# A change to a kernel

A Trainium2 kernel in raw Bass. Each change is traced through the code before it is run; then its result is given, and at the end why.

## The inputs

From the reference program:

~~~python
kernel_name = 'mk_early_fusion_d1_tok_img256_r4_e97e09'
~~~

The reference program's inputs, by name, type and shape:

~~~text
x: float32 [32, 1, 224, 224]
txt: float32 [32, 32, 64]
L0_tok_W: float32 [64, 64]
L0_tok_b: float32 [64]
L0_attn_Wq: float32 [64, 64]
L0_attn_bq: float32 [64]
L0_attn_Wk: float32 [64, 64]
L0_attn_bk: float32 [64]
L0_attn_Wv: float32 [64, 64]
L0_attn_bv: float32 [64]
L0_ffn_router_w1: float32 [64, 32]
L0_ffn_router_b1: float32 [32]
L0_ffn_router_w2: float32 [32, 6]
L0_ffn_router_b2: float32 [6]
L0_ffn_expert_w1: float32 [6, 64, 64]
L0_ffn_expert_b1: float32 [6, 64]
L0_ffn_expert_w2: float32 [6, 64, 64]
L0_ffn_expert_b2: float32 [6, 64]
L0_ffn_expert_w3: float32 [6, 64, 64]
L0_ffn_expert_b3: float32 [6, 64]
~~~

## The kernel

This version passes the check below. Parts that the changes do not touch are left out, as marked.

~~~python
from contextlib import ExitStack
import concourse.bass as bass
from concourse import mybir
F32 = mybir.dt.float32
F32R = mybir.dt.float32r
ALU = mybir.AluOpType
ACT = mybir.ActivationFunctionType
AX = mybir.AxisListType
P = 128
BATCH = 32
D = 64
IMG = 224
PATCH = 8
SIDE = IMG // PATCH
WP2 = SIDE // 4
HROW = IMG // 2
TXT = 32
NIMG = SIDE * SIDE // 2
TOK = SIDE * SIDE + TXT
HALF = TOK // 2
ROWS = 102
TT = HALF // ROWS
G = 2 * TT
NT = -(-TOK // P)
E_ = 6
RH = 32
PAIRS = E_ // 2
CHUNKS = 2 * PAIRS
EPS = 1e-5
SCALE = D ** -0.5
BIG = 3.0e38
RING = 3
LAG = dict(X=0, E=1, A=2, B=3, P=4, T=5, F=6)
DEPTH = max(LAG.values())
WORK = 5
def width(t):
    return min(P, TOK - P * t)
def score_tiles(j):
    return ((0,), (1,), (2,), (3, 4), (5,), (6,), ())[j]
def bank_users(j):
    out = []
    if j < CHUNKS:
        out += [("F", "hidden1", j)]
    out += [("B", "scores_t", j, 0), ("B", "scores_t", j, 1)]
    if j < CHUNKS:
        out += [("F", "spread", j), ("F", "hidden2", j)]
    if j == 0:
        out += [("E", "embed"), ("P", "attn", 0), ("P", "attn", 1)]
    out += [("A", "scores", t, h) for t in score_tiles(j) for h in (0, 1)]
    out += {
        0: [],
        1: [("E", "tokens"), ("T", "router", 0), ("T", "router", 1)],
        2: [("X", "patches"), ("T", "logits")],
        3: [("A", "values")],
        4: [("P", "norm2", 0), ("P", "norm2", 1), ("E", "norm1", 0), ("E", "norm1", 1)],
        5: [("E", "query", 0), ("E", "query", 1)],
        6: [("A", "shifted", 0), ("A", "shifted", 1), ("T", "weights", 0), ("T", "weights", 1),
            ("F", "back")],
    }[j]
    return out
class Use:
    def __init__(self, bank, filled, drained, step):
        self.bank, self.filled_at, self.drained_at, self.step = bank, filled, drained, step
    def filled(self):
        return self.filled_at + self.step.turn * self.step.filled_per_turn
    def drained(self):
        return self.drained_at + self.step.turn * self.step.drained_per_turn[self.bank]
    def read(self):
        return self.drained() + 1
class Step:
    def __init__(self, at, turn=0):
        self.at, self.turn = at, turn
    def runs(self, stage):
        return 0 <= self.at - LAG[stage] < BATCH
    def ring(self, stage):
        return (self.at - LAG[stage]) % RING
    def image(self, stage):
        return self.at - LAG[stage] + RING * self.turn
    def has(self, stage, back):
        return self.at - LAG[stage] - back >= 0
    def count(self, stage, each, part=None, back=0):
        b = self.at - LAG[stage] - back
        return b * each + (each if part is None else part) + self.turn * (RING * each)
    def ring_dma(self, stage, back=0):
        return 16 * ((self.at - LAG[stage] - back) // RING + 1) + self.turn * 16
FIRST_LOOPED = DEPTH + 1
TURNS = (BATCH - FIRST_LOOPED) // RING
AFTER_LOOP = FIRST_LOOPED + TURNS * RING
LAST = BATCH + DEPTH
def plan():
    uses, filled, drained = {}, 0, [0] * WORK
    in_step = [name for j in range(NT) for name in bank_users(j)]
    def walk(steps):
        nonlocal filled
        for s in steps:
            at = (s - FIRST_LOOPED) % RING * len(in_step)
            for n, (stage, *name) in enumerate(in_step):
                if Step(s).runs(stage):
                    bank = (at + n) % WORK
                    uses[s, tuple(name)] = (bank, filled + 1, drained[bank])
                    filled += 1
                    drained[bank] += 1
    walk(range(FIRST_LOOPED))
    before, were = filled, list(drained)
# ... lines 105 to 110 left out
    walk(range(AFTER_LOOP, LAST))
    return uses, per_turn, drained_per_turn
USES, FILLED_PER_TURN, DRAINED_PER_TURN = plan()
Step.filled_per_turn = FILLED_PER_TURN
Step.drained_per_turn = DRAINED_PER_TURN
def use(step, *name):
    return Use(*USES[step.at, name], step)
def last_use(step, *name):
    if step.at != AFTER_LOOP and step.at != FIRST_LOOPED:
        return Use(*USES[step.at - 1, name], step)
    turns = 1 if step.at == FIRST_LOOPED else 1 - TURNS
    at = FIRST_LOOPED + RING - 1
    bank, filled, drained = USES[at, name]
    return Use(bank, filled - turns * FILLED_PER_TURN, drained - turns * DRAINED_PER_TURN[bank], step)
for _name in (("query", 1), ("shifted", 1), ("weights", 1), ("norm2", 1), ("values",)):
    _u = last_use(Step(FIRST_LOOPED), *_name)
    assert (_u.bank, _u.filled_at, _u.drained_at) == USES[FIRST_LOOPED - 1, _name]
def run_steps(eng, body):
    for s in range(FIRST_LOOPED):
        body(Step(s))
    with eng.Fori(0, TURNS) as turn:
        for u in range(RING):
            body(Step(FIRST_LOOPED + u, turn))
    for s in range(AFTER_LOOP, LAST):
        body(Step(s))
def encoder_kernel(nc, x, txt, tok_W, tok_b, Wq, bq, Wk, bk, Wv, bv, r_w1, r_b1, r_w2, r_b2,
                   e_w1, e_b1, e_w2, e_b2, e_w3, e_b3, out):
    ctx = ExitStack()
    with ctx:
        def sb(name, shape, dt=F32):
            return ctx.enter_context(nc.sbuf_tensor(name, shape, dt))
        def sem(name):
            return ctx.enter_context(nc.semaphore(name))
        work = [ctx.enter_context(nc.psum_tensor(f"work{k}", [P, 512], F32)) for k in range(WORK)]
        ps_attn = ctx.enter_context(nc.psum_tensor("ps_attn", [P, 2, 512], F32))
        ps_moe = ctx.enter_context(nc.psum_tensor("ps_moe", [P, 512], F32))
# ... lines 147 to 155 left out
        NF = 2 * D + 2 * RH + E_ * D
        QC, VC, RC, EC = 0, D, 2 * D, 2 * D + 2 * RH
# ... lines 158 to 187 left out
        sq = {k: sb(f"sq{k}", [ROWS, G * D]) for k in (1, 2)}
        xn = {k: sb(f"xn{k}", [ROWS, G, 2 * D]) for k in (1, 2)}
        pair1 = sb("pair1", [P, RING, TOK], F32R)
        pair2 = sb("pair2", [P, RING, TOK], F32R)
        query_hi = sb("query_hi", [P, RING, TOK], F32R)
        values = sb("values", [P, RING, NT, D + 1])
        row_max = sb("row_max", [P, NT, 2])
        minus_max = sb("minus_max", [P, NT])
        max_diag = sb("max_diag", [P, TOK], F32R)
        shifted = [sb("shifted_hi", [P, RING, TOK], F32R), sb("shifted_lo", [P, RING, TOK], F32R)]
        probs = sb("probs", [P, 3, TOK])
        attn_t = sb("attn_t", [D + 1, TOK])
# ... lines 200 to 233 left out
        filled = sem("filled")
        drained = [sem(f"drained{k}") for k in range(WORK)]
        by_patch_ready = sem("by_patch_ready")
        patches_ready = sem("patches_ready")
        total_ready = {k: sem(f"total_ready{k}") for k in (1, 2)}
        norm_step = {k: sem(f"norm_step{k}") for k in (1, 2)}
        var_step = {k: sem(f"var_step{k}") for k in (1, 2)}
        hi1_ready = sem("hi1_ready")
        hi2_ready = sem("hi2_ready")
        max_ready = sem("max_ready")
        diag_ready = sem("diag_ready")
        shifted_hi = sem("shifted_hi")
# ... lines 246 to 255 left out
        EXPO_AT, GAP_AT, WEIGHTS_AT, ROUTE = 14, 17, 22, 25
        N_LOADS = 33
        N_CONSTS = 16 + E_
        N_PREP = 20
        block = ctx.enter_context(nc.Block())
        def groups(ap):
            return ap.rearrange("p (g d) -> p g d", d=D)
        def wide(stat_ap, n=D):
            return stat_ap.unsqueeze(2).broadcast_to([ROWS, G, n])
        def wait_read(eng, u):
            eng.wait_ge(drained[u.bank], u.read())
        @block.sync
        def _(sp):
            def load(dst, src):
                sp.dma_start(dst, src).then_inc(weights_loaded, 16)
# ... lines 271 to 292 left out
            def load_image(S):
                if S.has("X", RING):
                    sp.wait_ge(by_patch_ready, S.count("X", 1, back=RING))
                    sp.wait_ge(patches_ready, S.count("X", 1, back=RING))
                b = S.image("X")
                k = S.ring("X")
                rows = x[b, 0].rearrange("(r p) w -> r p w", p=PATCH)
                for h in range(2):
                    sp.dma_start(pixels[h * SIDE:(h + 1) * SIDE, k, :].rearrange("r (p w) -> r p w", p=PATCH),
                                 rows[:, :, h * HROW:(h + 1) * HROW]).then_inc(pixels_loaded[k], 16)
                sp.dma_start(text[:, k, :], txt[b].rearrange("(r p) d -> r (p d)", p=2)
                             ).then_inc(text_loaded[k], 16)
            def body(S):
                if S.runs("X"):
                    load_image(S)
                if S.runs("F"):
                    b = S.image("F")
                    k = S.ring("F")
                    wait_read(sp, use(S, "back"))
                    sp.dma_start(out[b].rearrange("(t r p) d -> r t (p d)", t=TT, r=ROWS),
                                 result[:, k, :].rearrange("r (t q) -> r t q", t=TT)
                                 ).then_inc(stored[k], 16)
# ... lines 315 to 318 left out
        def _(pool):
# ... lines 320 to 350 left out
            def norm(S, stage, k, x_ap):
                step = norm_step[k]
                total, mean = stat[k][:2]
                pool.wait_ge(total_ready[k], S.count(stage, 1))
                if S.has(stage, 1):
                    pool.wait_ge(var_step[k], S.count(stage, 2, 1, back=1))
                pool.tensor_tensor(mean[:, :], total[:, :], one_of_d[0:ROWS, :], ALU.mult).then_inc(step, 1)
                pool.wait_ge(step, S.count(stage, 5, 1))
                pool.tensor_tensor(groups(xc[k][:, :]), groups(x_ap), wide(mean[:, :]), ALU.subtract
                                   ).then_inc(step, 1)
                pool.wait_ge(step, S.count(stage, 5, 2))
                pool.tensor_tensor(sq[k][:, :], xc[k][:, :], xc[k][:, :], ALU.mult).then_inc(step, 1)
            def norm_end(S, stage, k):
                step = norm_step[k]
                _, _, _, var, rstd = stat[k]
                pool.wait_ge(var_step[k], S.count(stage, 2))
                pool.tensor_tensor(rstd[:, :], var[:, :], minus_half[0:ROWS, :], ALU.pow).then_inc(step, 1)
                pool.wait_ge(step, S.count(stage, 5, 4))
                if S.has(stage, 1):
                    pool.wait_ge({1: hi1_ready, 2: hi2_ready}[k], S.count(stage, 2, back=1))
                both = [ROWS, G, 2, D]
                pool.tensor_tensor(xn[k][:, :, :].rearrange("p g (k d) -> p g k d", k=2),
                                   groups(xc[k][:, :]).unsqueeze(2).broadcast_to(both),
                                   rstd[:, :].unsqueeze(2).unsqueeze(3).broadcast_to(both), ALU.mult
# ... lines 375 to 381 left out
                            if t == 0 and S.has("A", 1):
                                pool.wait_ge(shifted_hi, S.count("A", 2, back=1))
                            pool.tensor_tensor(max_diag[0:n, t * P:t * P + n], ident[0:n, 0:n],
                                               minus_max[0:n, t:t + 1].broadcast_to([n, n]), ALU.mult
                                               ).then_inc(diag_ready, 1)
                    if j == 0 and S.runs("P"):
                        for i in range(2):
                            wait_read(pool, use(S, "attn", i))
                        pool.tensor_tensor(h2[:, S.ring("P"), :], attn[:, :], h1[:, S.ring("P"), :],
                                           ALU.add).then_inc(h2_ready, 1)
                    if j == 1 and S.runs("P"):
                        norm(S, "P", 2, h2[:, S.ring("P"), :])
                    if j == 2:
                        if S.runs("E"):
                            norm(S, "E", 1, h1[:, S.ring("E"), :])
                        if S.runs("P"):
                            norm_end(S, "P", 2)
                    if j == 3 and S.runs("E"):
                        norm_end(S, "E", 1)
            run_steps(pool, body)
        @block.tensor
        def _(pe):
            pe.wait_ge(weights_loaded, 16 * N_LOADS)
            pe.wait_ge(consts_made, N_CONSTS)
            pe.transpose(ps_moe[:, 0:D], raw_tok[:, :], ident[0:D, 0:D])
            pe.matmul(ps_moe[0:D, P:2 * P], raw_first[:, QC:QC + D], center[:, :], start=True, stop=True)
            pe.matmul(ps_moe[0:D, 2 * P:3 * P], raw_k[:, :], center[:, :], start=True, stop=True)
            pe.matmul(ps_attn[:, 0, 0:EC], center[:, :], raw_first[:, 0:EC], start=True, stop=True)
            pe.matmul(ps_attn[:, 1, 0:NF - EC], center[:, :], raw_first[:, EC:NF], start=True, stop=True
                      ).then_inc(prep_filled, 1)
            pe.wait_ge(prep_copied, 4)
            pe.matmul(work[0][:, 0:P], query_t[:, :], key_t[:, :], start=True, stop=True
                      ).then_inc(prep_filled, 1)
            pe.wait_ge(prep_copied, N_PREP)
            def take(S, *name, after=()):
                u = use(S, *name)
                least = {u.bank: u.drained()} if u.drained_at > 0 else {}
                for v in after:
                    if v.bank != u.bank or v.drained_at + 1 > u.drained_at:
                        least[v.bank] = v.read()
                for bank, count in least.items():
                    pe.wait_ge(drained[bank], count)
                return work[u.bank]
            def two_passes(dst, w, c, n, rhs):
                pe.matmul(dst, w[0][:, c:c + n], rhs, start=True, stop=False)
                return pe.matmul(dst, w[1][:, c:c + n], rhs, start=False, stop=True)
            def attend(S, t):
                n = width(t)
                for h in range(2):
                    wait_read(pe, use(S, "scores_t", t, h))
                    if t == 0 and S.has("B", 1):
                        pe.wait_ge(attn_copied, S.count("B", 2, h + 1, back=1))
                    pe.matmul(ps_attn[0:D + 1, h, 0:HALF], values[0:n, S.ring("B"), t, :],
                              probs[0:n, t % 3, h * HALF:(h + 1) * HALF],
                              start=(t == 0), stop=(t == NT - 1)).then_inc(attended, 1)
            def experts_out(S, c):
                h, q = divmod(c, PAIRS)
                wait_read(pe, use(S, "spread", c))
                if q == 0 and (h == 1 or S.has("F", 1)):
                    pe.wait_ge(moe_copied, S.count("F", 2, h, back=0))
                pe.matmul(ps_moe[0:D, 0:HALF], w3[:, q, :], scaled[:, c % 2, :], start=(q == 0), stop=False)
                if q == PAIRS - 1:
                    pe.matmul(ps_moe[0:D, 0:HALF], b3[:, :],
                              weights_t[:, S.ring("F"), h * HALF:(h + 1) * HALF],
                              start=False, stop=True).then_inc(chunk_done, 1)
            def body(S):
                for j in range(NT):
                    h, q = divmod(j, PAIRS)
                    cols = slice(h * HALF, (h + 1) * HALF)
                    if j < CHUNKS and S.runs("F"):
                        bank = take(S, "hidden1", j)
                        two_passes(bank[:, 0:HALF], first_w, EC + q * P, P, pair2[:, S.ring("F"), cols]
                                   ).then_inc(filled, 1)
                    if S.runs("B"):
                        n, k = width(j), S.ring("B")
                        for half in range(2):
                            bank = take(S, "scores_t", j, half,
                                        after=[last_use(S, "shifted", half), last_use(S, "values")]
                                        if j == 0 else [])
                            for part in range(2):
                                mm = pe.matmul(bank[0:n, 0:HALF], pair1[:, k, j * P:j * P + n],
                                               shifted[part][:, k, half * HALF:(half + 1) * HALF],
                                               start=(part == 0), stop=(part == 1))
                            mm.then_inc(filled, 1)
                    if j >= 1 and S.runs("F"):
                        experts_out(S, j - 1)
                    if j < CHUNKS and S.runs("F"):
                        bank = take(S, "spread", j, after=[last_use(S, "weights", h)])
                        pe.matmul(bank[:, 0:HALF], pick[:, q * P:(q + 1) * P],
                                  weights_t[:, S.ring("F"), cols], start=True, stop=True
# ... lines 472 to 491 left out
                    if S.runs("A"):
                        k = S.ring("A")
                        for t in score_tiles(j):
                            n = width(t)
                            for h in range(2):
                                bank = take(S, "scores", t, h,
                                            after=[last_use(S, "query", 0), last_use(S, "query", 1)]
                                            if (t, h) == (0, 0) else [])
                                pe.matmul(bank[0:n, 0:HALF], query_hi[:, k, t * P:t * P + n],
                                          pair1[:, k, h * HALF:(h + 1) * HALF],
                                          start=True, stop=True).then_inc(filled, 1)
                    if j == 1 and S.runs("E"):
# ... lines 504 to 508 left out
                    if j == 1 and S.runs("T"):
                        k = S.ring("T")
                        for h in range(2):
                            bank = take(S, "router", h, after=[last_use(S, "norm2", h)])
                            two_passes(bank[0:2 * RH, 0:HALF], first_w, RC, 2 * RH,
                                       pair2[:, k, h * HALF:(h + 1) * HALF]).then_inc(filled, 1)
                    if j == 2 and S.runs("X"):
                        k = S.ring("X")
                        pe.wait_ge(by_patch_ready, S.count("X", 1))
                        pe.wait_ge(text_loaded[k], S.ring_dma("X"))
                        bank = take(S, "patches")
                        n = 2 * SIDE
                        pe.matmul(bank[:, 0:n], by_patch[:, 0:P], ident[0:n, 0:n], start=True, stop=True)
                        for w in range(1, WP2):
                            pe.transpose(bank[:, w * n:(w + 1) * n], by_patch[:, w * P:(w + 1) * P],
                                         ident[0:n, 0:n])
                        pe.transpose(bank[:, NIMG:HALF], text[:, k, :], ident[0:TXT // 2, 0:TXT // 2]
                                     ).then_inc(filled, 1)
                    if j == 2 and S.runs("T"):
                        bank = take(S, "logits", after=[use(S, "router", 0), use(S, "router", 1)])
                        for g in range(G):
                            mm = pe.matmul(bank[0:ROWS, g * 2 * E_:(g + 1) * 2 * E_],
                                           routed[:, g * ROWS:(g + 1) * ROWS], router2[:, :],
                                           start=True, stop=True)
                        mm.then_inc(filled, 1)
                    if j == 3 and S.runs("A"):
                        k = S.ring("A")
                        bank = take(S, "values")
                        for t in range(NT):
                            n = width(t)
                            for part in range(2):
                                mm = pe.matmul(bank[0:n, t * D:(t + 1) * D],
                                               pair1[:, k, t * P:t * P + n],
                                               first_w[part][:, VC:VC + D],
                                               start=(part == 0), stop=(part == 1))
                        mm.then_inc(filled, 1)
                    if j == 4 and S.runs("P"):
                        pe.wait_ge(norm_step[2], S.count("P", 5))
                        turn_tokens(S, "norm2", xn[2])
                    if j == 4 and S.runs("E"):
                        pe.wait_ge(norm_step[1], S.count("E", 5))
                        turn_tokens(S, "norm1", xn[1])
                    if j == 5 and S.runs("E"):
                        k = S.ring("E")
                        for h in range(2):
                            bank = take(S, "query", h, after=[use(S, "norm1", h)])
                            two_passes(bank[:, 0:HALF], score_w, 0, P, pair1[:, k, h * HALF:(h + 1) * HALF]
                                       ).then_inc(filled, 1)
                    if j == 6:
                        if S.runs("A"):
                            k = S.ring("A")
                            pe.wait_ge(diag_ready, S.count("A", NT))
                            for h in range(2):
                                cols = slice(h * HALF, (h + 1) * HALF)
                                bank = take(S, "shifted", h)
                                for part in range(2):
                                    pe.matmul(bank[:, 0:HALF], score_w[part][:, :], pair1[:, k, cols],
                                              start=(part == 0), stop=False)
                                pe.matmul(bank[:, 0:HALF], ones_r[:, :], max_diag[:, cols],
                                          start=False, stop=True).then_inc(filled, 1)
                        if S.runs("B"):
                            attend(S, NT - 1)
                        if S.runs("T"):
                            pe.wait_ge(route_step, S.count("T", ROUTE))
                            for i in range(2):
                                bank = take(S, "weights", i)
                                for g in range(G // 2):
                                    mm = pe.transpose(bank[0:4 * E_, g * ROWS:(g + 1) * ROWS],
                                                      wts_pair[:, i * (G // 2) + g, :],
                                                      ident[0:ROWS, 0:ROWS])
                                mm.then_inc(filled, 1)
                        if S.runs("F"):
                            pe.wait_ge(moe_copied, S.count("F", 2))
                            bank = take(S, "back")
                            pe.matmul(bank[0:ROWS, 0:D], moe_t[:, 0:ROWS], ident[0:D, 0:D],
                                      start=True, stop=True)
                            for g in range(1, G):
                                mm = pe.transpose(bank[0:ROWS, g * D:(g + 1) * D],
                                                  moe_t[:, g * ROWS:(g + 1) * ROWS], ident[0:D, 0:D])
                            mm.then_inc(filled, 1)
            def turn_tokens(S, name, src):
                for i in range(2):
                    bank = take(S, name, i)
                    for g in range(G // 2):
                        mm = pe.transpose(bank[:, g * ROWS:(g + 1) * ROWS], src[:, i * (G // 2) + g, :],
                                          ident[0:ROWS, 0:ROWS])
                    mm.then_inc(filled, 1)
            run_steps(pe, body)
        @block.scalar
        def _(act):
            act.wait_ge(weights_loaded, 16 * N_LOADS)
            def body(S):
                for j in range(NT):
# ... lines 602 to 614 left out
                    if S.runs("F"):
                        if j in (PAIRS, NT - 1):
                            h = 0 if j == PAIRS else 1
                            act.wait_ge(chunk_done, S.count("F", 2, h + 1))
                            act.activation(moe_t[:, h * HALF:(h + 1) * HALF], ps_moe[0:D, 0:HALF], ACT.Copy
# ... lines 620 to 624 left out
                                           bias=b2[:, j % PAIRS:j % PAIRS + 1]
                                           ).then_inc(drained[u.bank], 1)
                    if j == 4 and S.runs("T"):
                        act.wait_ge(route_step, S.count("T", ROUTE, EXPO_AT))
                        act.activation(expo[:, :, :], expo[:, :, :], ACT.Exp).then_inc(expo_ready, 1)
                    if j == 5 and S.runs("T"):
                        act.wait_ge(route_step, S.count("T", ROUTE, GAP_AT))
                        act.activation(gap_exp[:, :], gap[:, :], ACT.Exp).then_inc(gap_ready, 1)
                    if j == 0 and S.runs("E"):
                        u = use(S, "embed")
                        act.wait_ge(filled, u.filled())
                        act.activation(embed_t[:, 0:NIMG], work[u.bank][:, 0:NIMG], ACT.Identity,
                                       bias=tok_bias[:, :]).then_inc(drained[u.bank], 1)
                    if j == 1 and S.runs("E"):
                        u = use(S, "tokens")
                        act.wait_ge(filled, u.filled())
                        if S.has("E", RING):
                            act.wait_ge(h2_ready, S.count("E", 1, back=RING))
                        act.activation(h1[:, S.ring("E"), :], work[u.bank][0:ROWS, :], ACT.Copy
                                       ).then_inc(drained[u.bank], 1)
                    if j == 1 and S.runs("T"):
                        for h in range(2):
                            u = use(S, "router", h)
                            act.wait_ge(filled, u.filled())
                            act.activation(routed[:, h * HALF:(h + 1) * HALF],
                                           work[u.bank][0:2 * RH, 0:HALF], ACT.Relu
                                           ).then_inc(routed_hi, 1)
                    if j == 2:
                        if S.runs("X"):
                            u = use(S, "patches")
                            act.wait_ge(filled, u.filled())
                            act.activation(patches[:, :].rearrange("p (r h w) -> p w h r", h=2, w=WP2),
                                           work[u.bank][:, 0:NIMG].rearrange("p (w h r) -> p w h r", h=2, w=WP2),
                                           ACT.Copy).then_inc(patches_ready, 1)
                            act.activation(embed_t[:, NIMG:HALF], work[u.bank][:, NIMG:HALF], ACT.Copy
                                           ).then_inc(drained[u.bank], 1)
                    if j == 4:
                        if S.runs("P"):
                            high_half(S, "P", "norm2", pair2, hi2_ready)
                        if S.runs("E"):
                            high_half(S, "E", "norm1", pair1, hi1_ready)
                    if j == 5:
                        if S.runs("E"):
                            for h in range(2):
                                u = use(S, "query", h)
                                act.wait_ge(filled, u.filled())
                                act.activation(query_hi[:, S.ring("E"), h * HALF:(h + 1) * HALF],
                                               work[u.bank][:, 0:HALF], ACT.Copy
                                               ).then_inc(drained[u.bank], 1)
                    if j == 6:
                        if S.runs("A"):
                            for h in range(2):
                                u = use(S, "shifted", h)
                                act.wait_ge(filled, u.filled())
                                act.activation(shifted[0][:, S.ring("A"), h * HALF:(h + 1) * HALF],
                                               work[u.bank][:, 0:HALF], ACT.Copy).then_inc(shifted_hi, 1)
                        if S.runs("B"):
                            for h in range(2):
                                act.wait_ge(attended, S.count("B", 2 * NT, 2 * NT - 1 + h))
                                act.activation(attn_t[:, h * HALF:(h + 1) * HALF],
                                               ps_attn[0:D + 1, h, 0:HALF], ACT.Copy
                                               ).then_inc(attn_copied, 1)
                        if S.runs("T"):
                            for h in range(2):
                                u = use(S, "weights", h)
                                act.wait_ge(filled, u.filled())
                                act.activation(weights_t[:, S.ring("T"), h * HALF:(h + 1) * HALF],
                                               work[u.bank][0:4 * E_, 0:HALF], ACT.Copy
                                               ).then_inc(drained[u.bank], 1)
            def high_half(S, stage, name, pair, hi_ready):
                for h in range(2):
                    u = use(S, name, h)
                    act.wait_ge(filled, u.filled())
                    act.activation(pair[:, S.ring(stage), h * HALF:(h + 1) * HALF],
                                   work[u.bank][:, 0:HALF], ACT.Copy, bias=1.0 / D).then_inc(hi_ready, 1)
            run_steps(act, body)
        @block.vector
        def _(dve):
            made = 0
            def prep(instruction):
                nonlocal made
                made += 1
                instruction.then_inc(prep_copied, 1)
# ... lines 708 to 739 left out
            assert made == N_PREP
            def low_half(S, stage, name, pair, hi_ready):
                for h in range(2):
                    u = use(S, name, h)
                    cols = slice(h * HALF, (h + 1) * HALF)
                    dve.wait_ge(hi_ready, S.count(stage, 2, h + 1))
                    dve.scalar_tensor_tensor(out=pair[D:P, S.ring(stage), cols], in0=work[u.bank][D:P, 0:HALF],
                                             scalar=1.0 / D, in1=pair[D:P, S.ring(stage), cols].bitcast(F32),
                                             op0=ALU.add, op1=ALU.subtract
                                             ).then_inc(drained[u.bank], 1)
            def sum_tokens(S, stage, k, src):
                if S.has(stage, 1):
                    dve.wait_ge(norm_step[k], S.count(stage, 5, 1, back=1))
                dve.tensor_reduce(stat[k][0][:, :], groups(src), AX.X, ALU.add).then_inc(total_ready[k], 1)
            def variance(S, stage, k):
                _, _, squares, var, _ = stat[k]
                step = var_step[k]
                dve.wait_ge(norm_step[k], S.count(stage, 5, 3))
                dve.tensor_reduce(squares[:, :], groups(sq[k][:, :]), AX.X, ALU.add).then_inc(step, 1)
                dve.wait_ge(step, S.count(stage, 2, 1))
                dve.tensor_scalar(var[:, :], squares[:, :], 1.0 / D, EPS, ALU.mult, ALU.add).then_inc(step, 1)
            routed_steps = 0
            def route_from(k):
                nonlocal routed_steps
                routed_steps = k
            def step_done(S, instruction):
                nonlocal routed_steps
                routed_steps += 1
                instruction.then_inc(route_step, 1)
                dve.wait_ge(route_step, S.count("T", ROUTE, routed_steps))
            many = [ROWS, G, E_]
            def read_logits(S):
                def done(instruction):
                    step_done(S, instruction)
                route_from(0)
                u = use(S, "logits")
                dve.wait_ge(filled, u.filled())
                logits = work[u.bank][0:ROWS, 0:2 * E_ * G].rearrange("p (g e) -> p g e", e=2 * E_)
                done(dve.tensor_tensor(lg_hi[:, :, :], logits[:, :, 0:E_],
                                       router_bias[:, :].unsqueeze(1).broadcast_to(many), ALU.add))
                dve.tensor_tensor(lg[:, :, :], lg_hi[:, :, :], logits[:, :, E_:2 * E_], ALU.add
                                  ).then_inc(drained[u.bank], 1)
            def choose(S, n):
                def done(instruction):
                    step_done(S, instruction)
                left = (lg, lg_rest)[n]
                prios = prio[0:ROWS, :].unsqueeze(1).broadcast_to(many)
                if n == 0:
                    wait_read(dve, use(S, "logits"))
                    route_from(1)
                else:
                    route_from(7)
                done(dve.tensor_reduce(best[:, n, :], left[:, :, :], AX.X, ALU.max))
                done(dve.tensor_tensor(tie[:, :, :], left[:, :, :], wide(best[:, n, :], E_), ALU.is_equal))
                done(dve.tensor_tensor(tie[:, :, :], tie[:, :, :], prios, ALU.mult))
                done(dve.tensor_reduce(first_tie[:, :], tie[:, :, :], AX.X, ALU.max))
                done(dve.tensor_tensor(chosen[:, n, :, :], tie[:, :, :], wide(first_tie[:, :], E_),
                                       ALU.is_equal))
                if n == 0:
                    done(dve.scalar_tensor_tensor(out=lg_rest[:, :, :], in0=chosen[:, 0, :, :],
                                                  scalar=-BIG, in1=lg[:, :, :],
                                                  op0=ALU.mult, op1=ALU.add))
            def exponents(S):
                def done(instruction):
                    step_done(S, instruction)
                route_from(12)
                done(dve.tensor_tensor(expo[:, :, 0:E_], lg[:, :, :], wide(best[:, 0, :], E_), ALU.subtract))
                done(dve.tensor_tensor(expo[:, :, E_], best[:, 1, :], best[:, 0, :], ALU.subtract))
                assert routed_steps == EXPO_AT
            def second_gap(S):
                def done(instruction):
                    step_done(S, instruction)
                route_from(EXPO_AT)
                dve.wait_ge(expo_ready, S.count("T", 1))
                done(dve.tensor_reduce(expo_sum[:, :], expo[:, :, 0:E_], AX.X, ALU.add))
                done(dve.reciprocal(expo_inv[:, :], expo_sum[:, :]))
                done(dve.scalar_tensor_tensor(out=gap[:, :], in0=expo[:, :, E_], scalar=1.0,
                                              in1=expo_inv[:, :], op0=ALU.subtract, op1=ALU.mult))
                assert routed_steps == GAP_AT
            def weigh(S):
                def done(instruction):
                    step_done(S, instruction)
                route_from(GAP_AT)
                dve.wait_ge(gap_ready, S.count("T", 1))
                done(dve.tensor_scalar(gap[:, :], gap_exp[:, :], 1.0, None, ALU.add))
                done(dve.reciprocal(share[:, 0, :], gap[:, :]))
                done(dve.tensor_tensor(share[:, 1, :], gap_exp[:, :], share[:, 0, :], ALU.mult))
                done(dve.tensor_tensor(wsum[:, :, :, :], chosen[:, :, :, :],
                                       share[:, :, :].unsqueeze(3).broadcast_to([ROWS, 2, G, E_]), ALU.mult))
                done(dve.tensor_tensor(wts[:, :, :], wsum[:, 0, :, :], wsum[:, 1, :, :], ALU.add))
                assert routed_steps == WEIGHTS_AT
            def pair_weights(S):
                def done(instruction):
                    step_done(S, instruction)
                route_from(WEIGHTS_AT)
                done(dve.tensor_copy(wts_hi[:, :, :], wts[:, :, :]))
                both = [ROWS, G, 2, E_]
                pairs = wts_pair[:, :, :].rearrange("p g (k e) -> p g k e", k=2)
                high = wts_hi[:, :, :].bitcast(F32).unsqueeze(2).broadcast_to(both)
                done(dve.tensor_copy(pairs[:, :, :, 0:E_], high))
                done(dve.tensor_tensor(pairs[:, :, :, E_:2 * E_], wts[:, :, :].unsqueeze(2).broadcast_to(both),
                                       high, ALU.subtract))
                assert routed_steps == ROUTE
            def body(S):
                for j in range(NT):
                    if j == 1 and S.runs("X"):
                        k = S.ring("X")
                        dve.wait_ge(pixels_loaded[k], 2 * S.ring_dma("X"))
                        if S.has("X", 1):
                            dve.wait_ge(patches_ready, S.count("X", 1, back=1))
                        dve.tensor_copy(by_patch[:, :].rearrange("r (w p q) -> r p w q", p=PATCH, q=PATCH),
                                        pixels[:, k, :].rearrange("r (p w q) -> r p w q", p=PATCH, q=PATCH)
                                        ).then_inc(by_patch_ready, 1)
                    if j == 1 and S.runs("P"):
                        dve.wait_ge(h2_ready, S.count("P", 1))
                        sum_tokens(S, "P", 2, h2[:, S.ring("P"), :])
                    if j == 2 and S.runs("P"):
                        variance(S, "P", 2)
                    if j == 2 and S.runs("E"):
                        wait_read(dve, use(S, "tokens"))
                        sum_tokens(S, "E", 1, h1[:, S.ring("E"), :])
                    if j == 3 and S.runs("E"):
                        variance(S, "E", 1)
                    if S.runs("T"):
                        if j == 3:
                            choose(S, 0)
                        if j == 4:
                            exponents(S)
                        if j == 5:
                            second_gap(S)
                        if j == 6:
                            pair_weights(S)
                    if j < CHUNKS and S.runs("F"):
                        u = use(S, "spread", j)
                        dve.wait_ge(filled, u.filled())
                        wait_read(dve, use(S, "hidden2", j))
                        dve.tensor_tensor(scaled[:, j % 2, :], act2[:, j % 2, :], work[u.bank][:, 0:HALF],
                                          ALU.mult).then_inc(drained[u.bank], 1)
                    if j == 0 and S.runs("P"):
                        for i in range(2):
                            u = use(S, "attn", i)
                            gs = slice(i * (G // 2), (i + 1) * (G // 2))
                            src = work[u.bank][0:ROWS, 0:(G // 2) * (D + 1)].rearrange(
                                "p (g d) -> p g d", d=D + 1)
                            dve.wait_ge(filled, u.filled())
                            dve.reciprocal(inv_sum[:, gs], src[:, :, D]).then_inc(sums_inverted, 1)
                            dve.wait_ge(sums_inverted, S.count("P", 2, i + 1))
                            if S.has("P", 1):
                                dve.wait_ge(h2_ready, S.count("P", 1, back=1))
                            dve.tensor_tensor(groups(attn[:, :])[:, gs, :], src[:, :, 0:D],
                                              wide(inv_sum[:, :])[:, gs, :], ALU.mult
                                              ).then_inc(drained[u.bank], 1)
                    if S.runs("A"):
                        for t in score_tiles(j):
                            n = width(t)
                            for h in range(2):
                                u = use(S, "scores", t, h)
                                dve.wait_ge(filled, u.filled())
                                dve.tensor_reduce(row_max[0:n, t, h:h + 1], work[u.bank][0:n, 0:HALF],
                                                  AX.X, ALU.max).then_inc(drained[u.bank], 1)
                            for h in range(2):
                                wait_read(dve, use(S, "scores", t, h))
                            if S.has("A", 1):
                                dve.wait_ge(diag_ready, S.count("A", NT, t + 1, back=1))
                            dve.tensor_reduce(minus_max[0:n, t:t + 1], row_max[0:n, t, :], AX.X, ALU.max,
                                              negate=True).then_inc(max_ready, 1)
                    if j == 1 and S.runs("T"):
                        for h in range(2):
                            u = use(S, "router", h)
                            cols = slice(h * HALF, (h + 1) * HALF)
                            dve.wait_ge(routed_hi, S.count("T", 2, h + 1))
                            dve.scalar_tensor_tensor(out=routed[RH:2 * RH, cols],
                                                     in0=work[u.bank][RH:2 * RH, 0:HALF], scalar=0.0,
                                                     in1=routed[RH:2 * RH, cols].bitcast(F32),
                                                     op0=ALU.max, op1=ALU.subtract
                                                     ).then_inc(drained[u.bank], 1)
                    if j == 2 and S.runs("T"):
                        read_logits(S)
                    if j == 3 and S.runs("A"):
                        u = use(S, "values")
                        k = S.ring("A")
                        full = NT - 1
                        n = width(full)
                        dve.wait_ge(filled, u.filled())
                        dve.tensor_copy(values[:, k, 0:full, 0:D],
                                        work[u.bank][:, 0:full * D].rearrange("p (t d) -> p t d", d=D))
                        dve.tensor_copy(values[0:n, k, full, 0:D], work[u.bank][0:n, full * D:NT * D]
                                        ).then_inc(drained[u.bank], 1)
                    if j == 3 and S.runs("T"):
                        choose(S, 1)
                    if j == 4 and S.runs("P"):
                        low_half(S, "P", "norm2", pair2, hi2_ready)
                    if j == 4:
                        if S.runs("E"):
                            low_half(S, "E", "norm1", pair1, hi1_ready)
                    if j == 5 and S.runs("T"):
                        weigh(S)
                    if j == 6:
                        if S.runs("A"):
                            for h in range(2):
                                u = use(S, "shifted", h)
                                cols = slice(h * HALF, (h + 1) * HALF)
                                k = S.ring("A")
                                dve.wait_ge(shifted_hi, S.count("A", 2, h + 1))
                                dve.tensor_tensor(shifted[1][:, k, cols], work[u.bank][:, 0:HALF],
                                                  shifted[0][:, k, cols].bitcast(F32), ALU.subtract
                                                  ).then_inc(drained[u.bank], 1)
                        if S.runs("F"):
                            u = use(S, "back")
                            k = S.ring("F")
                            dve.wait_ge(filled, u.filled())
                            if S.has("F", RING):
                                dve.wait_ge(stored[k], S.ring_dma("F", back=RING))
                            dve.tensor_tensor(result[:, k, :], work[u.bank][0:ROWS, :], h2[:, k, :], ALU.add
                                              ).then_inc(drained[u.bank], 1)
            run_steps(dve, body)
    return nc
_INS = ["x", "txt", "L0_tok_W", "L0_tok_b", "L0_attn_Wq", "L0_attn_bq", "L0_attn_Wk", "L0_attn_bk",
        "L0_attn_Wv", "L0_attn_bv", "L0_ffn_router_w1", "L0_ffn_router_b1", "L0_ffn_router_w2",
        "L0_ffn_router_b2", "L0_ffn_expert_w1", "L0_ffn_expert_b1", "L0_ffn_expert_w2",
        "L0_ffn_expert_b2", "L0_ffn_expert_w3", "L0_ffn_expert_b3"]
def kernel(**inputs):
    import numpy as np
    import concourse.bacc as bacc
    from concourse.bass_utils import run_bass_kernel_spmd
    nc = bacc.Bacc("TRN2", target_bir_lowering=False, num_devices=1)
    arrays, args = {}, []
    for name in _INS:
        a = np.ascontiguousarray(inputs[name])
        arrays[f"in_{name}"] = a
        args.append(nc.dram_tensor(f"in_{name}", a.shape, mybir.dt.from_np(a.dtype), kind="ExternalInput").ap())
    out = nc.dram_tensor("out", (BATCH, TOK, D), F32, kind="ExternalOutput").ap()
    encoder_kernel(nc, *args, out)
    r = run_bass_kernel_spmd(nc, [arrays], core_ids=[0])
    return r.results[0]["out"]
~~~

## The check

Each version is built for the chip and then run in the instruction-level simulator with its race detector on. The run must end, and the outputs must be finite and agree with the reference within bounds. A version can fail by a data race, a semaphore race, a deadlock, NaN or inf, wrong values, a read of memory that it has not written, or a refusal by the build. The simulator fills memory that was never written with NaN and refuses most reads of bytes that still belong to an earlier tile. The race detector takes semaphore waits and drains, with what follows from them, as order. Queue order serves between TensorE's matmuls and transposes, except in the row-tile case below; on another engine it does not order a compute instruction's write after an earlier compute instruction's read, whatever the distance. It also counts as data races, when nothing orders them, two engines on one PSUM bank and 32-partition quadrant, reads included; two matmuls from different row tiles of one tiling mode into one bank and quadrant; and two Pool instructions in which different Q7 cores both read or both write the same 16 partitions, the cores being counted from each operand's start partition. A wait on an engine's compute instruction covers its earlier compute instructions. Most reads of SBUF or PSUM bytes last written under another tensor's name are refused, padding included.

## Change 1, to the kernel above

~~~diff
--- before.py
+++ after.py
@@ -36,7 +36,7 @@
 def width(t):
     return min(P, TOK - P * t)
 def score_tiles(j):
-    return ((0,), (1,), (2,), (3, 4), (5,), (6,), ())[j]
+    return ((0,), (1,), (2,), (3,), (4, 5), (6,), ())[j]
 def bank_users(j):
     out = []
     if j < CHUNKS:
@@ -52,9 +52,9 @@
         1: [("E", "tokens"), ("T", "router", 0), ("T", "router", 1)],
         2: [("X", "patches"), ("T", "logits")],
         3: [("A", "values")],
-        4: [("P", "norm2", 0), ("P", "norm2", 1), ("E", "norm1", 0), ("E", "norm1", 1)],
-        5: [("E", "query", 0), ("E", "query", 1)],
-        6: [("A", "shifted", 0), ("A", "shifted", 1), ("T", "weights", 0), ("T", "weights", 1),
+        4: [],
+        5: [("E", "norm1", 0), ("E", "norm1", 1), ("P", "norm2", 0), ("P", "norm2", 1)],
+        6: [("E", "query", 0), ("E", "query", 1), ("A", "shifted", 0), ("A", "shifted", 1), ("T", "weights", 0), ("T", "weights", 1),
             ("F", "back")],
     }[j]
     return out
@@ -415,12 +415,12 @@
             pe.wait_ge(prep_copied, N_PREP)
             def take(S, *name, after=()):
                 u = use(S, *name)
-                least = {u.bank: u.drained()} if u.drained_at > 0 else {}
+                least = {u.bank: (u.drained_at, u.drained)} if u.drained_at > 0 else {}
                 for v in after:
-                    if v.bank != u.bank or v.drained_at + 1 > u.drained_at:
-                        least[v.bank] = v.read()
-                for bank, count in least.items():
-                    pe.wait_ge(drained[bank], count)
+                    if v.drained_at + 1 > least.get(v.bank, (0,))[0]:
+                        least[v.bank] = (v.drained_at + 1, v.read)
+                for bank, (_, count) in least.items():
+                    pe.wait_ge(drained[bank], count())
                 return work[u.bank]
             def two_passes(dst, w, c, n, rhs):
                 pe.matmul(dst, w[0][:, c:c + n], rhs, start=True, stop=False)
@@ -542,13 +542,13 @@
                                                first_w[part][:, VC:VC + D],
                                                start=(part == 0), stop=(part == 1))
                         mm.then_inc(filled, 1)
-                    if j == 4 and S.runs("P"):
+                    if j == 5 and S.runs("E"):
+                        pe.wait_ge(norm_step[1], S.count("E", 5))
+                        turn_tokens(S, "norm1", xn[1])
+                    if j == 5 and S.runs("P"):
                         pe.wait_ge(norm_step[2], S.count("P", 5))
                         turn_tokens(S, "norm2", xn[2])
-                    if j == 4 and S.runs("E"):
-                        pe.wait_ge(norm_step[1], S.count("E", 5))
-                        turn_tokens(S, "norm1", xn[1])
-                    if j == 5 and S.runs("E"):
+                    if j == 6 and S.runs("E"):
                         k = S.ring("E")
                         for h in range(2):
                             bank = take(S, "query", h, after=[use(S, "norm1", h)])
@@ -658,12 +658,12 @@
                                            ACT.Copy).then_inc(patches_ready, 1)
                             act.activation(embed_t[:, NIMG:HALF], work[u.bank][:, NIMG:HALF], ACT.Copy
                                            ).then_inc(drained[u.bank], 1)
-                    if j == 4:
+                    if j == 5:
+                        if S.runs("E"):
+                            high_half(S, "E", "norm1", pair1, hi1_ready)
                         if S.runs("P"):
                             high_half(S, "P", "norm2", pair2, hi2_ready)
-                        if S.runs("E"):
-                            high_half(S, "E", "norm1", pair1, hi1_ready)
-                    if j == 5:
+                    if j == 6:
                         if S.runs("E"):
                             for h in range(2):
                                 u = use(S, "query", h)
@@ -853,13 +853,9 @@
                     if j == 1 and S.runs("P"):
                         dve.wait_ge(h2_ready, S.count("P", 1))
                         sum_tokens(S, "P", 2, h2[:, S.ring("P"), :])
-                    if j == 2 and S.runs("P"):
-                        variance(S, "P", 2)
                     if j == 2 and S.runs("E"):
                         wait_read(dve, use(S, "tokens"))
                         sum_tokens(S, "E", 1, h1[:, S.ring("E"), :])
-                    if j == 3 and S.runs("E"):
-                        variance(S, "E", 1)
                     if S.runs("T"):
                         if j == 3:
                             choose(S, 0)
@@ -913,6 +909,8 @@
                                                      in1=routed[RH:2 * RH, cols].bitcast(F32),
                                                      op0=ALU.max, op1=ALU.subtract
                                                      ).then_inc(drained[u.bank], 1)
+                    if j == 2 and S.runs("P"):
+                        variance(S, "P", 2)
                     if j == 2 and S.runs("T"):
                         read_logits(S)
                     if j == 3 and S.runs("A"):
@@ -927,11 +925,13 @@
                                         ).then_inc(drained[u.bank], 1)
                     if j == 3 and S.runs("T"):
                         choose(S, 1)
-                    if j == 4 and S.runs("P"):
-                        low_half(S, "P", "norm2", pair2, hi2_ready)
-                    if j == 4:
+                    if j == 3 and S.runs("E"):
+                        variance(S, "E", 1)
+                    if j == 5:
                         if S.runs("E"):
                             low_half(S, "E", "norm1", pair1, hi1_ready)
+                        if S.runs("P"):
+                            low_half(S, "P", "norm2", pair2, hi2_ready)
                     if j == 5 and S.runs("T"):
                         weigh(S)
                     if j == 6:
~~~

### Trace

1. The hunks in order.
 - `score_tiles`: (3,4) at j=3 becomes (3,), and j=4 takes (4,5).
 - `bank_users`: norm1 then norm2 move from j=4 to j=5; query moves to the head of j=6. This changes the work bank numbers and `filled`/`drained` counts.
 - `take`: `least` now holds pairs and keeps the largest count per bank.
 - TensorE: norm1, norm2 at j=5; query at j=6.
 - ScalarE: high halves at j=5, query copy at j=6.
 - VectorE: `variance` P goes later inside j=2, `variance` E later inside j=3; low halves at j=5. These touch `norm_step`, `var_step`, `hi1_ready`, `hi2_ready`, pair1 and pair2.
 Parts of plan, norm_end, and the tensor, scalar and Pool bodies are left out; nothing below guesses at them.

2. Does the new list match TensorE's issue order? The list with n: j0 0-9, j1 10-19, j2 20-28. j3: hidden1 29, scores_t 30-31, spread 32, hidden2 33, scores(3) 34-35, values 36. j4: 37-41 then scores 42-45. j5: 46-50, scores(6) 51-52, norm1 53-54, norm2 55-56. j6: scores_t 57-58, query 59-60, shifted 61-62, weights 63-64, back 65. The total is 66, as before. In the body, scores stand above `if j == 5 and S.runs("E")`, then P; at j=6 the query block stands above the `if j == 6:` block that holds shifted, weights, back. The printed order agrees, so `filled` counts name the right matmuls.

3. Banks: at is 0, 66, 132 over a ring, so offsets are 0, 1, 2 mod 5. n ≤ 28 and n ≥ 61 keep their old banks. Step 6 has offset 2, as does step 9, and every stage runs from step 6 (F: 6-6=0), so `last_use` at step 7 (step 9 minus one turn) equals step 6 and the import asserts hold. TURNS=8, AFTER_LOOP=31; step 31 still runs X, and `last_use` there adds 7 turns to step 9, which is step 30.

4. `take`: can the maximum lose a wait? `scores_t(0,0)` follows shifted 0 (n=61) and values (n=36): 25 apart, hence one bank. The earlier loop would have overwritten the shifted count with the smaller values count; `if v.drained_at + 1 > least.get(v.bank, (0,))[0]` keeps shifted. For half 1, shifted 62 and values 36 lie in different banks and both are waited on. For scores (0,0) at offset 66, position 74 is bank 4, and the previous query 0 at 59 is bank 4 too: the later `u.drained_at` stays. With v.drained_at=0 the test is 1>0 and the wait is kept. Static counts compare under one turn number, since both sides add the same per-turn amount for the bank. `count()` calls a bound method. No order is lost here.

5. Does the query read a complete pair1? Query h has `after=[use(S, "norm1", h)]`. Query 0 (59) reuses the bank of 54, norm1 1; query 1 (60) reuses 55, norm2 0, and waits on 54 explicitly. Low half: `dve.wait_ge(hi_ready, ...)` before writing and incrementing `drained`, so the drain also covers ScalarE's high half. Next step's scores(0,0) waits on both query drains by `last_use`, before reading query_hi and pair1. First trip: query runs at step 1, scores at step 2, key (1, query) exists. Middle: step 7 uses step 6. Last: A at step 33 uses E at step 32. Covered.

6. Overwrites in the rings. Image b's pair1 is written at step b+1, j=5, last read by scores_t at step b+3, j=6, and overwritten at step b+4, j=5. ScalarE first waits on `filled` of that norm1, a later TensorE instruction than the reads. pair2 is written at b+4, read by router at b+5 and hidden1 at b+6, overwritten at b+7, j=5: same closure. query_hi: written b+1, read b+2, overwritten b+4. Router waits `last_use(S, "norm2", h)`, whose VectorE drain now comes at j=5 of the previous step, still before. These hold.

7. Can bank waits form a cycle with the later VectorE work? j4: 45 needs 40, spread(4). VectorE does `exponents`, then spread, which needs hidden2 (41), already issued before scores. The scalar Exp for T stands after its hidden2 drain. 44 needs 39, 43 needs 38: scalar scores_t, filled earlier. j5: 53 needs 48; 54 needs 49, spread(5), behind `second_gap`, which needs only `expo_ready` from scalar j4; 55 needs 50; 56 needs 51, scores(6,0), which VectorE reduces before `low_half`. j6: 57 needs 52, 58 needs 53, 59 needs 54, 60 needs 55, 61 needs 56, all ending in VectorE low halves whose sources are filled; 62, 63 need scores_t by scalar; 64, 65 need query, which scalar copies ahead of shifted, attn and weights. Scalar's second moe copy waits `chunk_done` from experts_out(5), issued before query at j=6. Next step's positions 0-4 need weights, back and shifted as before. No cycle appears in the printed lines.

8. Does moving `variance` stall Pool against VectorE? P: Pool's `norm(S, "P", ...)` at j=1 gives step 3; VectorE's variance at j=2 comes after `sum_tokens` E, so Pool's `norm` E at j=2 gets `total_ready[1]` without needing it; then `norm_end` P gets `var_step[2]`. VectorE's scores(2) before it wait on TensorE, VectorE's own drains and the previous image's `diag_ready` only. E: variance after values at j=3, and Pool `norm_end` E at j=3 follows max_diag. TensorE asks for `norm_step` count 5 only at j=5, after issuing everything VectorE needs through j=4. That runs through.

9. Stat and xn reuse: `variance` waits norm_step 5b+3, which includes the old image's 5th increment, so var's earlier reader is past. Pool's second `norm` instruction waits `var_step` back=1 before anything overwrites sq. xn rewrite waits hi ready 2 back=1, now produced at the previous step's j=5, ahead of Pool's next j=2 or j=3; scalar waited for the transposes that read xn. Ordered by semaphores.

10. Same-engine VectorE hazard on row_max: the write of row_max t next image follows `filled` of scores; TensorE earlier waited `diag_ready` count NT for shifted, which Pool raised after `max_ready`, hence after the read of row_max. Tiles 4 and 5 write separate columns. Closed by that chain.

11. PSUM sharing: ScalarE reads a norm bank, then VectorE only after `hi_ready`, then TensorE only after `drained`. The Trainium skill's PSUM page flags two engines on one bank and quadrant as a collision even for reads; these waits separate them. Operands and shapes are unchanged, so nothing new meets a legality rule, and no buffer grows.

12. Weighing: no printed line leaves a fault. The riskiest access is the next step's `scores_t(0,0)` reading shifted when shifted 0 shares a bank with values; the maximum in `take` closes it. The residue is the left-out lines. The forecast is that the version passes.

Verdict before the run: it passes the check (chance of passing: 93 in 100).

### Result

The version passed the check.

## Why change 1 passed

A near version failed with a data race:

~~~text
RaceCondition: Single-core race (core 0)
WRITE(shifted_hi) without proper synchronization with prior op READ(shifted_hi) which is PE instruction #200, but this WRITE is only synchronized with PE instructions through #194.
Prior Instruction I-1197 :  PE Matmult wait:S[drained3]>=13 out=[dt.float32@work1_set:[[512, 128], [1, 408]]] in=[dt.float32r@shifted_hi_set+816:[[2448, 128], [1, 408]], dt.float32r@pair1_set+816:[[2448, 128], [1, 128]]] start_tensor_calc=True stop_tensor_calc=False tile_size=(128, 128) tile_position=(0, 0) 
[cut]
~~~

From that version to this one:

~~~diff
--- before.py
+++ after.py
@@ -416,10 +416,10 @@
             def take(S, *name, after=()):
                 u = use(S, *name)
-                least = {u.bank: u.drained()} if u.drained_at > 0 else {}
+                least = {u.bank: (u.drained_at, u.drained)} if u.drained_at > 0 else {}
                 for v in after:
-                    if v.bank != u.bank or v.drained_at + 1 > u.drained_at:
-                        least[v.bank] = v.read()
-                for bank, count in least.items():
-                    pe.wait_ge(drained[bank], count)
+                    if v.drained_at + 1 > least.get(v.bank, (0,))[0]:
+                        least[v.bank] = (v.drained_at + 1, v.read)
+                for bank, (_, count) in least.items():
+                    pe.wait_ge(drained[bank], count())
                 return work[u.bank]
             def two_passes(dst, w, c, n, rhs):
~~~

The riskiest spot is `scores_t(0,0)` reading `shifted`. Its `take` gets `after=[last_use(S, "shifted", half), last_use(S, "values")]`. The new list puts values at n=36 and shifted 0 at n=61, 25 apart, so they always share one of five banks. `if v.drained_at + 1 > least.get(v.bank, (0,))[0]:` keeps the larger count, so TensorE waits until shifted 0 is drained.

The near version had `least[v.bank] = v.read()`, where values overwrites shifted. Its message shows this. I-1197 writes `work1` and reads ring 1 of `shifted_hi`, which is `scores_t(0,0)` at step 4. In step 3 values and shifted 0 both lie in bank 3. Recounting that bank's uses gives values 13, scores(6,0) 14 and shifted 0 15. The printed wait is `S[drained3]>=13`: values only. The write is likely the ScalarE copy of shifted 0 in step 3, which should come before the read; the message does not name it.

The old `take` was safe before because values stood at n=38, against shifted at 61 and 62: bank residues 3, 1 and 2, so no entry was overwritten. The rule comes from the code: one wait per bank must carry the largest count. The message confirms it. The pass is in the simulator; a chip was not run.

The trace in hindsight. Step 4 decided it: it named the overwritten shifted count and the comparison that keeps it, as the near run then showed. One statement is false. Step 7 says of 57 to 61 "all ending in VectorE low halves". 57 waits on 52, which is scores(6,1), drained by a `tensor_reduce`; only 53 to 56 are norm uses. The conclusion survives, since that reduce precedes `low_half` on VectorE. Step 7's scalar drains of scores_t and step 8's Pool order around max_diag lean on partly left-out lines. The pass settles those doubts, and the absence of a deadlock, for the simulator only.

To carry over. When a change moves entries in a rotating bank list, recompute which awaited uses now share a bank, and check that code keeping one wait per bank retains the largest count rather than the last one written.
